# A change to a kernel

A Trainium2 kernel in raw Bass. Each change is traced through the code before it is run; then its result is given, and at the end why.

## The inputs

From the reference program:

~~~python
kernel_name = 'mk_xattn_ffn_d4_seqx_r8_9b6396'
~~~

The reference program's inputs, by name, type and shape:

~~~text
x: float32 [16, 128, 256]
ctx_512: float32 [16, 128, 64]
L0_xattn_Wc: float32 [256, 256]
L0_xattn_bc: float32 [256]
L0_ffn_router_w: float32 [2048, 256]
L0_ffn_router_b: float32 [2048]
L0_ffn_expert_w: float32 [8, 256, 256]
L0_ffn_expert_b: float32 [8, 256]
L1_xattn_Wq: float32 [2048, 256]
L1_xattn_w_kc_q: float32 [16, 128, 192]
L1_xattn_w_kc_kv: float32 [16, 128, 64]
L1_xattn_W_qr: float32 [16, 192, 64]
L1_xattn_W_kr: float32 [16, 64, 64]
L1_xattn_Wo: float32 [256, 2048]
L1_ffn_w_gate: float32 [704, 256]
L1_ffn_w_up: float32 [704, 256]
L1_ffn_w_down: float32 [256, 704]
L1_ffn_up_reorder_index: int32 [256]
L1_ffn_down_reorder_index: int32 [704]
L2_xattn_Wq: float32 [2048, 256]
L2_xattn_w_kc_q: float32 [16, 128, 192]
L2_xattn_w_kc_kv: float32 [16, 128, 64]
L2_xattn_W_qr: float32 [16, 192, 64]
L2_xattn_W_kr: float32 [16, 64, 64]
L2_xattn_Wo: float32 [256, 2048]
L2_ffn_gate_w: float32 [16, 256]
L2_ffn_u: float32 [1024, 256]
L2_ffn_g: float32 [1024, 256]
L2_ffn_d: float32 [256, 1024]
L3_xattn_Wq: float32 [256, 256]
L3_xattn_Wkv_expand: float32 [512, 64]
L3_xattn_Wout: float32 [256, 256]
L3_ffn_gate_w: float32 [256, 16]
L3_ffn_expert_bias: float32 [16]
L3_ffn_shared_gate_w: float32 [256, 128]
L3_ffn_shared_up_w: float32 [256, 128]
L3_ffn_shared_down_w: float32 [128, 256]
L3_ffn_experts_gate_up: float32 [16, 256, 256]
L3_ffn_experts_down: float32 [16, 128, 256]
~~~

## The kernel

This version passes the check below. Parts that the changes do not touch are left out, as marked.

~~~python
from contextlib import ExitStack
import numpy as np
import concourse.bass as bass
from concourse import mybir
F32 = mybir.dt.float32
BF16 = mybir.dt.bfloat16
I32 = mybir.dt.int32
ALU = mybir.AluOpType
ACT = mybir.ActivationFunctionType
AX = mybir.AxisListType
P = 128
TILES = 16
D = 256
KC = D // P
H = 16
# ... lines 16 to 22 left out
FF1 = 704
# ... lines 24 to 26 left out
FP8_MAX = 448.0
# ... lines 28 to 54 left out
        return np.repeat(np.sin(f), 2, axis=-1), np.repeat(np.cos(f), 2, axis=-1)
# ... lines 56 to 66 left out
class Steps:
    def __init__(self, eng, sem, per=0):
        self.eng, self.sem, self.per, self.i, self.k, self.base = eng, sem, per, 0, 0, 0
    def tile(self, i):
        self.i, self.k = i, 0
    def __call__(self, ins):
        self.k += 1
        ins.then_inc(self.sem, 1)
        self.eng.wait_ge(self.sem, self.i * self.per + (self.k + self.base))
    def go(self, ins):
        self.k += 1
        ins.then_inc(self.sem, 1)
        return self.k
    def need(self, k):
        self.eng.wait_ge(self.sem, self.i * self.per + (k + self.base))
    def end(self):
# ... lines 83 to 88 stand in the diff
    return ap.rearrange("p (k a) -> p k a", a=1).to_broadcast([ap.shape[0], ap.shape[1], n])
def build(nc, ins, out, stop=99):
    ctx = ExitStack()
    with ctx:
# ... lines 93 to 95 left out
        def sems(prefix, names):
            made = {n: scope[-1].enter_context(nc.semaphore(prefix + "_" + n)) for n in names.split()}
            owned.extend(made.values())
            return made
        cat, cn = const_layout()
        X = sb("X", [P, TILES, D])
# ... lines 102 to 105 left out
        xn = sb("xn", [P, D])
        xnT = sb("xnT", [P, KC, P])
# ... lines 108 to 113 left out
        vcur = sb("vcur", [P, H * 17])
        st6 = sb("st6", [P, 6])
        mv = sb("mv", [P, 2])
        vr = sb("vr", [P, 1])
        mhalf = sb("mhalf", [P, 1])
        rstd = sb("rstd", [P, 1])
        warm = sb("warm", [P, 1])
# ... lines 121 to 124 left out
        ps = ctx.enter_context(nc.psum_tensor("ps", [P, 8, 512], F32))
# ... lines 126 to 128 left out
        ident, ones, pair = const("ident"), const("ones"), const("pair")
        G = sems("g", "consts x ctx out half wl kv kvt kvs b w bs b3 one3")
        class Arena:
            def __init__(self, at=0):
                self.at = at
            def take(self, n, rows=P):
                a = arena[0:rows, self.at:self.at + n]
                self.at += n
# ... lines 137 to 143 stand in the diff
            dve.sem_inc(S["seen"], 1)
            dve.bn_aggr(mv[:, :], st6[:, :]).then_inc(S["mv"], 1)
# ... lines 146 to 151 stand in the diff
            pool.tensor_tensor(rstd[:, :], vr[:, :], mhalf[:, :], ALU.pow).then_inc(S["rstd"], 1)
        def norm_pe(pe, S, i):
            pe.wait_ge(S["xn"], i + 1)
            for c in range(KC):
                t = pe.transpose(ps[:, 4, c * P:(c + 1) * P], xn[:, c * P:(c + 1) * P], ident)
            t.then_inc(S["xT"], 1)
        def norm_act(act, S, i):
            act.wait_ge(S["xT"], i + 1)
            act.activation(xnT[:, :, :], ps[:, 4, 0:KC * P].rearrange("p (c s) -> p c s", c=KC), ACT.Copy).then_inc(S["xnT"], 1)
        TAIL = "mx sub exp prT prTs pv rden cN cT cTs o xo"
        def softmax_dve(dve, S, i):
            for b in range(4):
                sc = ps[:, b, :].rearrange("p (k t) -> p k t", k=4)
                dve.wait_ge(S["sc"], 4 * i + (b + 1))
# ... lines 166 to 184 left out
            dve.tensor_tensor(row(X, i), ps[:, 7, 0:D], row(X, i), ALU.add).then_inc(S["xo"], 1)
# ... lines 186 to 196 left out
        def weigh_pe(pe, S, i, w, v_of):
# ... lines 198 to 203 left out
            for b in range(4):
                if b < 3:
                    turn(b + 1)
                pe.wait_ge(S["prTs"], 4 * i + (b + 1))
# ... lines 208 to 214 stand in the diff
            for q in range(n // g):
                pe.wait_ge(S["cN"], 4 * i + (4 if n == 2 else 2 * q + 2))
                for k in range(g):
                    c = q * g + k
                    t = pe.transpose(ps[:, 5 + q, k * P:(k + 1) * P], cN[:, c * P:(c + 1) * P], ident)
                t.then_inc(S["cT"], 1)
            for q in range(n // g):
                pe.wait_ge(S["cTs"], (n // g) * i + (q + 1))
# ... lines 223 to 242 stand in the diff
                front(i + 2)
            step(LAST - 1)
            divide_dve(dve, S, LAST, w, cN_of)
            add_out_dve(dve, S, LAST)
            dve.wait_ge(S["xo"], TILES)
        def gpsimd_order(pool, S, front, dst, src):
            def values(i):
# ... lines 250 to 263 stand in the diff
                prT_act(act, S, i, 1)
                exp_act(act, S, i, scale, 3)
                prT_act(act, S, i, 2)
                prT_act(act, S, i, 3)
            def step(i):
# ... lines 269 to 278 stand in the diff
                front(i + 2)
# ... lines 280 to 292 stand in the diff
            scores(LAST)
            project(LAST - 1, True)
            weigh(LAST)
            project(LAST, False)
        NORM = "bn seen mv var rstd xn xT xnT sc dve"
        with nc.Block() as block:
# ... lines 299 to 302 left out
            def _(sp):
                sp.dma_start(C[:, :], ins["consts"]).then_inc(G["consts"], 16)
                sp.dma_start(CTX[:, :, :], ins["ctx"]).then_inc(G["ctx"], 16)
                sp.dma_start(X[:, :, :], ins["x"]).then_inc(G["x"], 16)
# ... lines 307 to 341 left out
        A = Arena(AFTER_A0)
# ... lines 343 to 358 left out
        def split_bias(pool):
            st = Steps(pool, G["bs"])
            pool.memset(ones3, 1.0).then_inc(G["one3"], 1)
            pool.wait_ge(G["b"], 32)
            for k in range(3):
                st(pool.tensor_copy(parts[:, k, :, :], b16))
# ... lines 365 to 374 stand in the diff
            with nc.Block() as block:
                @block.sync
                def _(sp):
                    sp.dma_start(rep, ins["ctx_rep"]).then_inc(S["w"], 16)
                    sp.dma_start(wc, ins["w0c"]).then_inc(S["w"], 16)
                    sp.dma_start(bc, ins["b0c"]).then_inc(S["w"], 16)
                    load_f0(sp)
                @block.gpsimd
                def _(pool):
                    v4 = va.rearrange("p t (g n) -> p t g n", g=4)
                    pool.wait_ge(G["ctx"], 16)
                    pool.memset(v4[:, :, :, 16:17], 1.0).then_inc(S["pl"], 1)
                    for g in range(4):
# ... lines 388 to 408 stand in the diff
                    def scores(i):
                        pe.wait_ge(S["xnT"], i + 1)
                        pe.wait_ge(S["kd"], 2 * i + 2)
                        for j in range(4):
                            r = slice(32 * j, 32 * j + 32)
                            if not first(i):
                                pe.wait_ge(S["cN"], 4 * i + (j - 3))
                            for c in range(2):
                                t = pe.matmul(ps[:, j, c * 256:(c + 1) * 256], xnT[r, c, :],
                                              kcur[r, c * 256:(c + 1) * 256], start=True, stop=True)
                            t.then_inc(S["sc"], 1)
                    def weigh(i):
# ... lines 421 to 428 stand in the diff
            def experts(n):
                return A.take(n * D).rearrange("p (e o) -> p e o", e=n)
            xTs = [xnT[:, :, :], A.take(KC * P).rearrange("p (c s) -> p c s", c=KC)]
# ... lines 432 to 440 left out
            def bc(ap, n):
                return ap.rearrange("p (a o) -> p a o", a=1).to_broadcast([P, n, D])
            def steps(eng, body):
                body(0, 0)
                body(1, 1)
                with eng.Fori(0, (TILES - 4) // 2) as k:
                    for u in range(2):
# ... lines 448 to 455 stand in the diff
                    def body(i, u):
                        if not last(i, 2):
                            norm_pool(pool, S, i + 2)
                        pool.wait_ge(S["m1"], i + 1)
                        if not (type(i) is int and i < 2):
                            pool.wait_ge(S["ce"], E0 * i - E0)
                        pool.sem_inc(S["pl"], 1)
                        pool.tensor_tensor(EX[u], L[u], bc(hi1, E0), ALU.subtract).then_inc(S["sub"], 1)
                        pool.wait_ge(S["ex"], i + 1)
                        pool.sem_inc(S["pl"], 1)
                        pool.tensor_tensor(df, df, ones[:, 0:1].to_broadcast([P, D]), ALU.add).then_inc(S["ex1"], 1)
                        pool.wait_ge(S["mask"], i + 1)
                        pool.wait_ge(S["exps"], i + 1)
                        pool.sem_inc(S["pl"], 1)
# ... lines 470 to 474 left out
                def _(pe):
# ... lines 476 to 493 left out
                    def logits(i, u):
                        pe.wait_ge(S["xnT"], i + 1)
                        def free(q):
# ... lines 497 to 499 left out
                    def outputs(i, u):
                        def free(q):
# ... lines 502 to 523 left out
                            act.sem_inc(S["seen"], 1)
# ... lines 525 to 551 left out
                        dve.sem_inc(S["seen"], 1)
                        dve.bn_aggr(mv[:, :], st6[:, :]).then_inc(S["mv"], 1)
                        dve.wait_ge(S["mv"], i + 1)
                        dve.tensor_scalar(vr[:, :], mv[:, 1:2], EPS, None, ALU.add).then_inc(S["var"], 1)
# ... lines 556 to 559 left out
                        dve.tensor_scalar(xn[:, :], row(X, i), mv[:, 0:1], rstd[:, 0:1], ALU.subtract, ALU.mult).then_inc(S["xn"], 1)
# ... lines 561 to 615 left out
        def latent_attn(layer):
# ... lines 617 to 695 left out
            with nc.Block() as block:
# ... lines 697 to 703 stand in the diff
                            for g in range(G8):
                                pool.wait_ge(S["qp"], G8 * i + (g + 1))
                                if g >= 2:
                                    pool.wait_ge(S["r"], G8 * i + (g - 1))
                                for f in range(2):
                                    t = pool.tensor_tensor(qr2[:, g % 2, f, :, :], qc[:, g % 2, f, :, :], qs[:, g % 2, 1 - f, :, :], ALU.add)
                                t.then_inc(S["qs"], 1)
                    gpsimd_order(pool, S, front, vcur[:, 0:DC + 1], KVA)
                @block.vector
                def _(dve):
                    cN_v = cN[:, :].rearrange("p (a k v d) -> p a k v d", a=2, k=4, v=2)
# ... lines 715 to 721 stand in the diff
                                dve.wait_ge(S["ql"], G8 * i + (g + 1))
                                if g >= 2:
                                    dve.wait_ge(S["qs"], G8 * i + (g - 1))
                                for f in range(2):
                                    dve.tensor_tensor(qc[:, g % 2, f, :, :], q[:, f, :, :], tab("cosq", f), ALU.mult)
                                    t = dve.tensor_tensor(qs[:, g % 2, f, :, :], q[:, f, :, :], tab("sinq", f), ALU.mult)
                                t.then_inc(S["qp"], 1)
                        else:
                            dve.wait_ge(S["r"], 2 * i + 2)
                            dve.tensor_copy(rT[:, 4:8, :], ps[:, 6, :].rearrange("p (m s) -> p m s", m=4)).then_inc(S["rTs"], 1)
                    attn_vector(dve, S, front, lambda i: None, DC + 1, lambda b: cN_v[:, b // 2, :, b % 2, :])
# ... lines 733 to 739 stand in the diff
                    attn_scalar(act, S, front, 1.0, 8)
                @block.tensor
                def _(pe):
# ... lines 743 to 751 left out
                    def rotated(i, g):
                        pe.wait_ge(S["qs"], G8 * i + (g + 1))
                        for k in range(2):
                            for f in range(2):
                                t = pe.matmul(ps[DC * k:DC * k + DC, 6 + g // 4, (g % 4) * P:(g % 4 + 1) * P], dm[:, f, 2 * g + k, :],
# ... lines 757 to 763 stand in the diff
                            for g in range(1, G8):
                                queries(i, g)
                                rotated(i, g - 1)
                            rotated(i, G8 - 1)
                        else:
                            for q in range(2):
                                for k in range(4):
                                    for c in range(KC):
                                        m = 4 * q + k
                                        t = pe.matmul(ps[:, 5 + q, k * P:(k + 1) * P], af[:, c * 1024 + m * P:c * 1024 + (m + 1) * P], xnT[:, c, :],
                                                      start=(c == 0), stop=(c == KC - 1))
                                t.then_inc(S["r"], 1)
                    def scores(i):
                        pe.wait_ge(S["rTs"], 2 * i + 2)
                        pe.wait_ge(S["kc"], i + 1)
                        for a in range(2):
                            if not first(i):
                                pe.wait_ge(S["cN"], 4 * i + (2 * a - 2))
                            for k in range(4):
                                for v in range(2):
                                    r = slice(DC * v, DC * v + DC)
                                    t = pe.matmul(ps[:, 2 * a + v, k * P:(k + 1) * P], rT[r, 4 * a + k, :], kcur[r, 0:P], start=True, stop=True)
                                    if k == 3:
                                        t.then_inc(S["sc"], 1)
# ... lines 788 to 797 stand in the diff
            nat["d"] = A.take(KC * FF1).rearrange("p (c n) -> p c n", c=KC)
            V = A.take(FC1 * D)
            M = A.take(FC1 * D)
            Q = A.take(FC1 * D // 2).bitcast(BF16)
            qT = {n: A.take(KC * FF1 // 2).bitcast(BF16).rearrange("p (c n) -> p c n", c=KC) for n in "gu"}
            qT["d"] = A.take(FC1 * D // 2).bitcast(BF16).rearrange("p (c n) -> p c n", c=FC1)
            ws = {"g": A.take(FF1), "u": A.take(FF1), "d": A.take(D)}
            dg = A.take(FC1 * P)
# ... lines 806 to 809 left out
            xqT = A.take(KC * P // 2).bitcast(BF16).rearrange("p (c s) -> p c s", c=KC)
            sm = A.take(8)
            psb = ps[:, :, :].rearrange("p b n -> p (b n)").bitcast(BF16)
            def quantise(dve, st, dst, v, m):
                st(dve.tensor_scalar(m.bitcast(I32), v.bitcast(I32), 0x7F800000, None, ALU.bitwise_and))
                st(dve.tensor_scalar(m, m, 2.0 ** -6, 1.5 * 2.0 ** 20, ALU.max, ALU.mult))
                st(dve.tensor_tensor(v, v, m, ALU.add))
                return dve.tensor_tensor(dst, v, m, ALU.subtract)
            with nc.Block() as block:
# ... lines 819 to 877 left out
                def _(act):
                    for k, n in enumerate("dgu"):
# ... lines 880 to 882 left out
                        act.activation(ws[n], flat[:, 0:w], ACT.Copy).then_inc(S["bcs"], 1)
                        act.wait_ge(S["qT"], k + 1)
                        if n == "d":
                            act.activation(qT["d"][:, 0:FC1 - 1, :], psb[:, 0:(FC1 - 1) * D].rearrange("p (c n) -> p c n", n=D), ACT.Copy)
                            act.activation(qT["d"][0:FL1, FC1 - 1, :], psb[0:FL1, (FC1 - 1) * D:FC1 * D], ACT.Copy).then_inc(S["qTs"], 1)
                        else:
                            act.activation(qT[n], psb[:, 0:2048].rearrange("p (c n) -> p c n", c=2)[:, :, 0:FF1], ACT.Copy).then_inc(S["qTs"], 1)
                    act.wait_ge(S["qTs"], 3)
            with nc.Block() as block:
                @block.gpsimd
                def _(pool):
                    with pool.Fori(0, TILES) as i:
# ... lines 895 to 931 stand in the diff
                        t.then_inc(S["xqT"], 1)
                        pe.wait_ge(S["xqTs"], i + 1)
                        for q, n in enumerate("gu"):
                            for a, b in ((0, 512), (512, FF1)):
# ... lines 936 to 941 stand in the diff
                            t = pe.transpose(psb[0:h, 5120 + c * P:5120 + (c + 1) * P], Q[:, D + c * P:D + c * P + h], idb)
                        t.then_inc(S["tT"], 1)
                        pe.wait_ge(S["tTs"], 2 * i + 2)
                        for c in range(FC1):
# ... lines 946 to 962 stand in the diff
            with nc.Block() as block:
                @block.gpsimd
                def _(pool):
                    with pool.Fori(0, TILES) as i:
                        norm_pool(pool, S, i)
                @block.vector
                def _(dve):
                    with dve.Fori(0, TILES) as i:
                        norm_dve(dve, None, S, i)
                        dve.wait_ge(S["lg"], i + 1)
                        dve.tensor_copy(row(LG, i), ps[:, 5, 0:E2]).then_inc(S["lgs"], 1)
# ... lines 974 to 989 left out
        def top_two(dve, st, Z, s1, s2, w, m1, m2, top):
            first = const("first").rearrange("p (a e) -> p a e", a=1).to_broadcast([P, TILES, E2])
# ... lines 992 to 1001 left out
        def layer2_ffn():
# ... lines 1003 to 1008 left out
            V, m, eq, gt = (A.take(P) for _ in range(4))
            T, cand, add = (A.take(1).bitcast(I32) for _ in range(3))
# ... lines 1011 to 1099 left out
            with nc.Block() as block:
# ... lines 1101 to 1131 left out
                def _(dve):
                    st = Steps(dve, S["q"], 8)
                    with dve.Fori(0, TILES // GT) as i:
                        st.tile(i)
                        for b in range(8):
                            z = 3 * (b % 2)
                            dve.wait_ge(S["sil"], 8 * i + (b + 1))
# ... lines 1139 to 1142 left out
                        for k in range(GT):
                            dve.wait_ge(S["o"], GT * i + (k + 1))
                            xk = X[:, bass.ds(i * GT + k, 1), :].rearrange("p a n -> p (a n)")
                            dve.tensor_tensor(xk, ps[:, 6 + k % 2, 0:D], xk, ALU.add).then_inc(S["xo"], 1)
# ... lines 1147 to 1153 stand in the diff
            ct = A.take(TILES * P, DC).rearrange("p (t s) -> p t s", t=TILES)
            idb = A.take(P // 2).bitcast(BF16)
            cab = A.take(P).bitcast(BF16).rearrange("p (k t) -> p k t", k=2)
            qT = A.take(KC * P).rearrange("p (c s) -> p c s", c=KC)
            kd = kcur[:, :].rearrange("p (c v s) -> p c v s", c=2, v=2)
            ccur = rT[0:DC, 0, :]
            v17 = vcur[:, :].rearrange("p (h n) -> p h n", h=H)
            with nc.Block() as block:
# ... lines 1162 to 1166 left out
                def _(pool):
                    pool.memset(v17[:, :, 16:17], 1.0).then_inc(S["on"], 1)
# ... lines 1169 to 1174 stand in the diff
                        front(i + 1)
                @block.vector
                def _(dve):
                    dve.tensor_copy(idb, ident).then_inc(S["on"], 1)
                    dve.tensor_copy(cab, const("causal").rearrange("p (a t) -> p a t", a=1).to_broadcast([P, 2, P])).then_inc(S["on"], 1)
                    cN_v = cN[:, 0:D].rearrange("p (c j v d) -> p c j v d", c=2, j=4, v=2)
                    dve.wait_ge(S["on"], 3)
# ... lines 1182 to 1192 stand in the diff
                            act.activation(kd[:, :, v, :], ps[:, 5, KC * P:2 * KC * P].rearrange("p (c s) -> p c s", c=KC), ACT.Copy,
                                           scale=pair[:, v:v + 1]).then_inc(S["kd"], 1)
                    attn_scalar(act, S, front, 0.25, 2)
                @block.tensor
                def _(pe):
# ... lines 1198 to 1204 stand in the diff
                        pe.matmul(ps[:, 6, 0:D], ccur, wv, start=True, stop=True).then_inc(S["v"], 1)
                        pe.wait_ge(S["xnT"], i + 1)
                        for m in range(2):
                            for c in range(KC):
                                pe.matmul(ps[:, 5, m * P:(m + 1) * P], wq[:, c * D + m * P:c * D + (m + 1) * P], xnT[:, c, :], start=(c == 0), stop=(c == KC - 1))
                        for m in range(2):
                            t = pe.matmul(ps[:, 5, (2 + m) * P:(3 + m) * P], wk[:, m * P:(m + 1) * P], ccur, start=True, stop=True)
                        t.then_inc(S["qk"], 1)
                    def scores(i):
                        pe.wait_ge(S["qks"], i + 1)
                        pe.wait_ge(S["kd"], 2 * i + 2)
                        for j in range(4):
# ... lines 1217 to 1219 left out
                            for c in range(2):
                                o = ps[:, j, c * 256:(c + 1) * 256]
                                pe.matmul(o, qT[r, c, :], kcur[r, c * 256:(c + 1) * 256], start=True, stop=False)
                                t = pe.matmul(o, idb, cab, start=False, stop=True)
                            t.then_inc(S["sc"], 1)
# ... lines 1225 to 1231 stand in the diff
            A = Arena()
            gw = A.take(KC * E2)
# ... lines 1234 to 1237 left out
            gu = A.take(KC * E2 * 2 * FF3).rearrange("p (c e n) -> p c e n", c=KC, e=E2)
            dn = A.take(E2 * D).rearrange("p (e n) -> p e n", e=E2)
            sgu = A.take(KC * 2 * FF3).rearrange("p (c n) -> p c n", c=KC)
# ... lines 1241 to 1279 left out
                    def down(i, e):
                        pe.wait_ge(S["h"], NE * i + (e + 1))
                        if e >= 2:
                            pe.wait_ge(S["xo"], NE * i + (e - 1))
                        wt = dn[:, e, :] if e < E2 else sdn
                        for k in range(GT):
                            t = pe.matmul(ps[:, 4 + 2 * (e % 2) + k // 2, (k % 2) * D:(k % 2 + 1) * D], HT[:, e % 2, k * P:(k + 1) * P], wt, start=True, stop=True)
                        t.then_inc(S["o"], 1)
# ... lines 1288 to 1348 left out
        with nc.Block() as block:
            @block.sync
            def _(sp):
                sp.dma_start(out, X[:, :, :]).then_inc(G["out"], 16)
                sp.wait_ge(G["out"], 16)
STOP = 8
def kernel(**inputs):
    import concourse.bacc as _bacc
    from concourse.bass_utils import run_bass_kernel_spmd as _run
    g = {k: np.asarray(v) for k, v in inputs.items()}
# ... lines 1359 to 1361 left out
    a = {"x": g["x"].transpose(1, 0, 2), "consts": const_values(), "ctx": g["ctx_512"].transpose(1, 0, 2)}
# ... lines 1363 to 1369 stand in the diff
    a["b0e"] = g["L0_ffn_expert_b"].reshape(1, -1)
# ... lines 1371 to 1399 left out
~~~

## The check

Each version is built for the chip and then run in the instruction-level simulator with its race detector on. The run must end, and the outputs must be finite and agree with the reference within bounds. A version can fail by a data race, a semaphore race, a deadlock, NaN or inf, wrong values, a read of memory that it has not written, or a refusal by the build. The simulator fills memory that was never written with NaN and refuses most reads of bytes that still belong to an earlier tile.

## Change 1, to the kernel above

~~~diff
--- before.py
+++ after.py
@@ -83,6 +83,8 @@
         assert self.k == self.per, (self.k, self.per)
 def first(i):
     return type(i) is int and i == 0
+def last(i, ahead):
+    return type(i) is int and i + ahead >= TILES
 def row(t, i):
     return t[:, bass.ds(i, 1), :].rearrange("p a n -> p (a n)")
 def cols(ap, n):
@@ -137,7 +139,7 @@
                 assert self.at <= ARN, self.at
                 return a
         LN_STEPS = 1
-        def norm_dve(dve, st, S, i):
+        def norm_dve(dve, st, S, i, turned="xT"):
             xt = row(X, i)
             dve.bn_stats(st6[:, :], xt).then_inc(S["bn"], 1)
             dve.wait_ge(S["bn"], i + 1)
@@ -146,6 +148,8 @@
             dve.wait_ge(S["mv"], i + 1)
             dve.tensor_scalar(vr[:, :], mv[:, 1:2], EPS, None, ALU.add).then_inc(S["var"], 1)
             dve.wait_ge(S["rstd"], i + 1)
+            if not first(i):
+                dve.wait_ge(S[turned], i)
             dve.tensor_scalar(xn[:, :], xt, mv[:, 0:1], rstd[:, 0:1], ALU.subtract, ALU.mult).then_inc(S["xn"], 1)
         def norm_pool(pool, S, i):
             pool.wait_ge(S["var"], i + 1)
@@ -208,7 +212,7 @@
                 for k in range(4):
                     t = pe.matmul(ps[:, b, k * w:(k + 1) * w], prT[:, 4 * b + k, :], v_of(b, k), start=True, stop=True)
                 t.then_inc(S["pv"], 1)
-        def project_pe(pe, S, i, n, wout, free=None, bias=None):
+        def project_pe(pe, S, i, n, wout, free=None):
             g = min(n, 4)
             if free is not None:
                 free()
@@ -223,20 +227,22 @@
                 for k in range(g):
                     c = q * g + k
                     t = pe.matmul(ps[:, 7, 0:D], cT[:, c * P:(c + 1) * P], wout[:, c * D:(c + 1) * D],
-                                  start=(c == 0), stop=(c == n - 1 and bias is None))
-            if bias is not None:
-                t = pe.matmul(ps[:, 7, 0:D], ones[0:1, :], bias, start=False, stop=True)
+                                  start=(c == 0), stop=(c == n - 1))
             t.then_inc(S["o"], 1)
         LAST = TILES - 1
         def attn_vector(dve, S, front, after, w, cN_of):
             def step(i):
+                if not last(i, 2):
+                    norm_dve(dve, None, S, i + 2)
                 divide_dve(dve, S, i, w, cN_of)
                 after(i + 1)
                 softmax_dve(dve, S, i + 1)
                 add_out_dve(dve, S, i)
+            norm_dve(dve, None, S, 0)
             front(0)
             after(0)
             softmax_dve(dve, S, 0)
+            norm_dve(dve, None, S, 1)
             front(1)
             with dve.Fori(0, LAST - 1) as i:
                 step(i)
@@ -250,14 +256,17 @@
                 pool.wait_ge(S["pv"], 4 * i)
                 pool.sem_inc(S["seen2"], 1)
                 pool.tensor_copy(dst, row(src, i)).then_inc(S["vc"], 1)
+            norm_pool(pool, S, 0)
             front(0)
             pool.tensor_copy(dst, src[:, 0, :]).then_inc(S["vc"], 1)
+            norm_pool(pool, S, 1)
             front(1)
             with pool.Fori(0, LAST - 1) as i:
+                norm_pool(pool, S, i + 2)
                 values(i + 1)
                 front(i + 2)
             values(LAST)
-        def attn_scalar(act, S, front, scale, n):
+        def attn_scalar(act, S, front, scale, n, keys=lambda i: None):
             def weigh(i):
                 prT_act(act, S, i, 0)
                 exp_act(act, S, i, scale, 2)
@@ -269,10 +278,18 @@
                 weigh(i)
                 exp_act(act, S, i + 1, scale, 0)
                 exp_act(act, S, i + 1, scale, 1)
+                if not last(i, 2):
+                    norm_act(act, S, i + 2)
                 cT_act(act, S, i, n)
+                if not last(i, 2):
+                    keys(i + 2)
+            norm_act(act, S, 0)
+            keys(0)
             front(0)
             exp_act(act, S, 0, scale, 0)
             exp_act(act, S, 0, scale, 1)
+            norm_act(act, S, 1)
+            keys(1)
             front(1)
             with act.Fori(0, LAST - 1) as i:
                 step(i)
@@ -280,13 +297,16 @@
             step(LAST - 1)
             weigh(LAST)
             cT_act(act, S, LAST, n)
-        def attn_tensor(pe, front, scores, weigh, project):
+        def attn_tensor(pe, S, front, scores, weigh, project):
+            norm_pe(pe, S, 0)
             front(0)
             scores(0)
+            norm_pe(pe, S, 1)
             front(1)
             with pe.Fori(0, LAST - 1) as i:
                 weigh(i)
                 scores(i + 1)
+                norm_pe(pe, S, i + 2)
                 project(i, True)
                 front(i + 2)
             weigh(LAST - 1)
@@ -365,10 +385,10 @@
                 st(pool.tensor_tensor(b16, b16, parts[:, k, :, :], ALU.subtract))
             pool.wait_ge(G["one3"], 1)
         def layer0_attn():
-            S = sems("a0", NORM + " " + TAIL + " w kd pl vc seen2")
+            S = sems("a0", NORM + " " + TAIL + " w kd pl vc seen2 xb")
             A = Arena()
             wc = A.take(KC * D)
-            bc = A.take(D, 1)
+            bc = A.take(D)
             rep = A.take(KC * TILES * P).rearrange("p (c t s) -> p c t s", c=KC, t=TILES)
             va = A.take(TILES * 68).rearrange("p (t n) -> p t n", t=TILES)
             kd = kcur[:, :].rearrange("p (c v s) -> p c v s", c=2, v=2)
@@ -388,21 +408,25 @@
                         pool.tensor_copy(v4[:, :, g, 0:16], CTX[:, :, 16 * g:16 * g + 16]).then_inc(S["pl"], 1)
                     pool.wait_ge(S["pl"], 5)
                     split_bias(pool)
-                    gpsimd_order(pool, S, lambda i: norm_pool(pool, S, i), vcur[:, 0:68], va)
+                    pool.wait_ge(S["w"], 48)
+                    def front(i):
+                        pool.wait_ge(S["xn"], i + 1)
+                        pool.sem_inc(S["seen2"], 1)
+                        pool.tensor_tensor(row(X, i), row(X, i), bc, ALU.add).then_inc(S["xb"], 1)
+                    gpsimd_order(pool, S, front, vcur[:, 0:68], va)
                 @block.vector
                 def _(dve):
                     dve.wait_ge(G["x"], 16)
                     cN_v = cN[:, 0:D].rearrange("p (c j v d) -> p c j v d", c=2, j=4, v=2)
-                    attn_vector(dve, S, lambda i: norm_dve(dve, None, S, i), lambda i: None, 17, lambda b: cN_v[:, :, b, :, :])
+                    attn_vector(dve, S, lambda i: None, lambda i: dve.wait_ge(S["xb"], i + 1), 17, lambda b: cN_v[:, :, b, :, :])
                 @block.scalar
                 def _(act):
                     act.wait_ge(S["w"], 48)
-                    def front(i):
-                        norm_act(act, S, i)
+                    def keys(i):
                         src = rep[:, :, bass.ds(i, 1), :].rearrange("p c a s -> p c (a s)")
                         for v in range(2):
                             act.activation(kd[:, :, v, :], src, ACT.Copy, scale=pair[:, v:v + 1]).then_inc(S["kd"], 1)
-                    attn_scalar(act, S, front, 0.25, 2)
+                    attn_scalar(act, S, lambda i: None, 0.25, 2, keys)
                 @block.tensor
                 def _(pe):
                     pe.wait_ge(S["w"], 48)
@@ -421,8 +445,7 @@
                         pe.wait_ge(S["vc"], i + 1)
                         weigh_pe(pe, S, i, 17,
                                  lambda j, k: vcur[:, 17 * ((8 * (k // 2) + 2 * j) // 4):17 * ((8 * (k // 2) + 2 * j) // 4) + 17])
-                    attn_tensor(pe, lambda i: norm_pe(pe, S, i), scores, weigh,
-                                lambda i, free: project_pe(pe, S, i, 2, wc, None, bc))
+                    attn_tensor(pe, S, lambda i: None, scores, weigh, lambda i, free: project_pe(pe, S, i, 2, wc))
         def layer0_ffn():
             S = sems("f0", "bn seen mv var rstd xn xT xnT lg lgs net m1 d ex sub exps me mask ex1 wt fin ce eo xo pl")
             A = Arena(AFTER_F0)
@@ -448,8 +471,6 @@
                         body(2 * k + (2 + u), u)
                 body(TILES - 2, 0)
                 body(TILES - 1, 1)
-            def last(i, ahead):
-                return type(i) is int and i + ahead >= TILES
             with nc.Block() as block:
                 @block.gpsimd
                 def _(pool):
@@ -697,7 +718,8 @@
                 @block.gpsimd
                 def _(pool):
                     def front(i):
-                        norm_pool(pool, S, i)
+                        if not first(i):
+                            pool.wait_ge(S["sc"], 4 * i)
                         pool.sem_inc(S["seen2"], 1)
                         pool.tensor_copy(kcur[:, 0:P], row(KVT, i)).then_inc(S["kc"], 1)
                         if rot:
@@ -715,7 +737,6 @@
                     def tab(name, f):
                         return const(name, HQ)[:, f * P:(f + 1) * P].rearrange("p (a s) -> p a s", a=1).to_broadcast([HQ, 2, P])
                     def front(i):
-                        norm_dve(dve, None, S, i)
                         if rot:
                             for g in range(G8):
                                 q = ps[0:HQ, 4 + g % 2, :].rearrange("p (f k s) -> p f k s", f=2, k=2)
@@ -733,7 +754,6 @@
                 @block.scalar
                 def _(act):
                     def front(i):
-                        norm_act(act, S, i)
                         for q in range(2 if rot else 1):
                             act.wait_ge(S["r"], G8 * i + (4 * q + 4) if rot else 2 * i + 1)
                             act.activation(rT[:, 4 * q:4 * q + 4, :], ps[:, (6 if rot else 5) + q, :].rearrange("p (m s) -> p m s", m=4), ACT.Copy).then_inc(S["rTs"], 1)
@@ -757,7 +777,6 @@
                                               qr2[:, g % 2, f, k, :], start=(f == 0), stop=(f == 1))
                         t.then_inc(S["r"], 1)
                     def front(i):
-                        norm_pe(pe, S, i)
                         pe.wait_ge(S["xnT"], i + 1)
                         if rot:
                             queries(i, 0)
@@ -788,10 +807,10 @@
                     def weigh(i):
                         pe.wait_ge(S["vc"], i + 1)
                         weigh_pe(pe, S, i, DC + 1, lambda b, k: vcur[:, 0:DC + 1])
-                    attn_tensor(pe, front, scores, weigh,
+                    attn_tensor(pe, S, front, scores, weigh,
                                 lambda i, free: project_pe(pe, S, i, 8, bf, (lambda: pe.wait_ge(S["rTs"], 2 * i + 4)) if free else None))
         def layer1_ffn():
-            S = sems("f1", NORM + " warm dve2 idx wd ga pq qT qTs dg bc bcs ax xq xqT xqTs gu sgu sil ts tq tT tTs o xo")
+            S = sems("f1", NORM + " warm dve2 idx wd ga pq qT qTs dg bc bcs ax xq xqT xqTs gu sgu sil ts tq tT tTs o xo rq hq rs")
             A = Arena()
             idx = A.take(FC1).bitcast(I32)
             nat = {n: A.take(FC1 * D).rearrange("p (c n) -> p c n", c=FC1) for n in "gu"}
@@ -895,37 +914,56 @@
                         norm_pool(pool, S, i)
                 @block.vector
                 def _(dve):
-                    st = Steps(dve, S["dve2"], 17)
+                    rows_, hid, res = Steps(dve, S["rq"], 7), Steps(dve, S["hq"], 9), Steps(dve, S["rs"], 1)
                     xq = Q[:, 0:D]
                     tq = Q[:, D:D + FF1]
                     G_, U_ = GU[:, 0:FF1], GU[:, FF1:2 * FF1]
-                    with dve.Fori(0, TILES) as i:
-                        st.tile(i)
-                        norm_dve(dve, st, S, i)
+                    def rows_in(i):
+                        rows_.tile(i)
+                        norm_dve(dve, None, S, i, "xq")
                         dve.wait_ge(S["xn"], i + 1)
-                        st(dve.tensor_reduce(sm[:, 0:1], xn[:, :], AX.X, ALU.max, apply_absolute_value=True))
-                        st(dve.tensor_scalar(sm[:, 0:1], sm[:, 0:1], 1.0 / FP8_MAX, None, ALU.mult))
-                        st(dve.reciprocal(sm[:, 1:2], sm[:, 0:1]))
-                        st(dve.tensor_scalar(V[:, 0:D], xn[:, :], sm[:, 1:2], None, ALU.mult))
-                        quantise(dve, st, xq, V[:, 0:D], M[:, 0:D]).then_inc(S["xq"], 1)
+                        rows_(dve.tensor_reduce(sm[:, 0:1], xn[:, :], AX.X, ALU.max, apply_absolute_value=True))
+                        rows_(dve.tensor_scalar(sm[:, 0:1], sm[:, 0:1], 1.0 / FP8_MAX, None, ALU.mult))
+                        rows_(dve.reciprocal(sm[:, 1:2], sm[:, 0:1]))
+                        rows_(dve.tensor_scalar(V[:, 0:D], xn[:, :], sm[:, 1:2], None, ALU.mult))
+                        quantise(dve, rows_, xq, V[:, 0:D], M[:, 0:D]).then_inc(S["xq"], 1)
+                        rows_.end()
+                    def gate_up(i):
+                        hid.tile(i)
                         dve.wait_ge(S["gu"], i + 1)
                         dve.scalar_tensor_tensor(G_, ps[:, 0:2, :].rearrange("p b n -> p (b n)")[:, 0:FF1], sm[:, 0:1], ws["g"], ALU.mult, ALU.mult).then_inc(S["sgu"], 1)
-                        st(dve.scalar_tensor_tensor(U_, ps[:, 2:4, :].rearrange("p b n -> p (b n)")[:, 0:FF1], sm[:, 0:1], ws["u"], ALU.mult, ALU.mult))
+                        hid(dve.scalar_tensor_tensor(U_, ps[:, 2:4, :].rearrange("p b n -> p (b n)")[:, 0:FF1], sm[:, 0:1], ws["u"], ALU.mult, ALU.mult))
+                    def hidden(i):
                         dve.wait_ge(S["sil"], i + 1)
-                        st(dve.tensor_tensor(U_, G_, U_, ALU.mult))
-                        st(dve.tensor_reduce(sm[:, 2:3], U_, AX.X, ALU.max, apply_absolute_value=True))
-                        st(dve.tensor_scalar(sm[:, 2:3], sm[:, 2:3], 1.0 / FP8_MAX, None, ALU.mult))
-                        st(dve.reciprocal(sm[:, 3:4], sm[:, 2:3]))
-                        st(dve.tensor_scalar(V[:, 0:FF1], U_, sm[:, 3:4], None, ALU.mult))
-                        quantise(dve, st, tq, V[:, 0:FF1], M[:, 0:FF1]).then_inc(S["tq"], 1)
+                        hid(dve.tensor_tensor(U_, G_, U_, ALU.mult))
+                        hid(dve.tensor_reduce(sm[:, 2:3], U_, AX.X, ALU.max, apply_absolute_value=True))
+                        hid(dve.tensor_scalar(sm[:, 2:3], sm[:, 2:3], 1.0 / FP8_MAX, None, ALU.mult))
+                        hid(dve.reciprocal(sm[:, 3:4], sm[:, 2:3]))
+                        hid(dve.tensor_scalar(V[:, 0:FF1], U_, sm[:, 3:4], None, ALU.mult))
+                        quantise(dve, hid, tq, V[:, 0:FF1], M[:, 0:FF1]).then_inc(S["tq"], 1)
+                    def result(i):
+                        dve.wait_ge(S["tq"], i + 1)
                         dve.wait_ge(S["o"], i + 1)
-                        st(dve.scalar_tensor_tensor(V[:, 0:D], ps[:, 7, 0:D], sm[:, 2:3], ws["d"], ALU.mult, ALU.mult))
+                        res.tile(i)
+                        res(dve.scalar_tensor_tensor(V[:, 0:D], ps[:, 7, 0:D], sm[:, 2:3], ws["d"], ALU.mult, ALU.mult))
                         dve.tensor_tensor(row(X, i), row(X, i), V[:, 0:D], ALU.add).then_inc(S["xo"], 1)
                         dve.wait_ge(S["xo"], i + 1)
-                        st.end()
+                    def step(i):
+                        gate_up(i)
+                        if not first(i):
+                            result(i - 1)
+                        if not last(i, 1):
+                            rows_in(i + 1)
+                        hidden(i)
+                    rows_in(0)
+                    step(0)
+                    with dve.Fori(0, TILES - 2) as i:
+                        step(i + 1)
+                    step(TILES - 1)
+                    result(TILES - 1)
                 @block.tensor
                 def _(pe):
-                    with pe.Fori(0, TILES) as i:
+                    def gate_up(i):
                         pe.wait_ge(S["xq"], i + 1)
                         for c in range(KC):
                             t = pe.transpose(psb[:, 4096 + c * P:4096 + (c + 1) * P], Q[:, c * P:(c + 1) * P], idb)
@@ -936,6 +974,7 @@
                                 for c in range(KC):
                                     t = pe.matmul(ps[:, 2 * q + a // 512, 0:b - a], xqT[:, c, :], qT[n][:, c, a:b], start=(c == 0), stop=(c == KC - 1))
                         t.then_inc(S["gu"], 1)
+                    def down(i):
                         pe.wait_ge(S["tq"], i + 1)
                         for c in range(FC1):
                             h = P if c < FC1 - 1 else FL1
@@ -946,17 +985,31 @@
                             h = P if c < FC1 - 1 else FL1
                             t = pe.matmul(ps[:, 7, 0:D], tqT[0:h, c, :], qT["d"][0:h, c, :], start=(c == 0), stop=(c == FC1 - 1))
                         t.then_inc(S["o"], 1)
+                    gate_up(0)
+                    with pe.Fori(0, TILES - 1) as i:
+                        gate_up(i + 1)
+                        down(i)
+                    down(TILES - 1)
                 @block.scalar
                 def _(act):
-                    act.activation(warm[:, :], warm[:, :], ACT.Silu).then_inc(S["warm"], 1)
-                    with act.Fori(0, TILES) as i:
+                    def rows_in(i):
                         act.wait_ge(S["xqT"], i + 1)
                         act.activation(xqT, psb[:, 4096:4096 + KC * P].rearrange("p (c s) -> p c s", c=KC), ACT.Copy).then_inc(S["xqTs"], 1)
+                    def gate(i):
                         act.wait_ge(S["sgu"], i + 1)
                         act.activation(GU[:, 0:FF1], GU[:, 0:FF1], ACT.Silu).then_inc(S["sil"], 1)
+                    def hidden(i):
                         act.wait_ge(S["tT"], i + 1)
                         act.activation(tqT[:, 0:FC1 - 1, :], psb[:, 5120:5120 + (FC1 - 1) * P].rearrange("p (c s) -> p c s", s=P), ACT.Copy).then_inc(S["tTs"], 1)
                         act.activation(tqT[0:FL1, FC1 - 1, :], psb[0:FL1, 5120 + (FC1 - 1) * P:5120 + FC1 * P], ACT.Copy).then_inc(S["tTs"], 1)
+                    act.activation(warm[:, :], warm[:, :], ACT.Silu).then_inc(S["warm"], 1)
+                    rows_in(0)
+                    with act.Fori(0, TILES - 1) as i:
+                        gate(i)
+                        rows_in(i + 1)
+                        hidden(i)
+                    gate(TILES - 1)
+                    hidden(TILES - 1)
         GT = 4
         GN = GT * P
         def route(layer, S, XT, LG, gw):
@@ -1147,7 +1200,7 @@
                         dve.wait_ge(S["xo"], GT * i + GT)
                         st.end()
         def layer3_attn():
-            S = sems("a3", "seen bn mv var rstd xn xT xnT sc dve " + TAIL + " w kd cc qk qks v vs on")
+            S = sems("a3", "seen bn mv var rstd xn xT xnT sc dve " + TAIL + " w kd cc qk qks v vs on seen2")
             A = Arena()
             wq, wo = A.take(KC * D), A.take(KC * D)
             wk, wv = A.take(D, DC), A.take(D, DC)
@@ -1169,6 +1222,9 @@
                     pool.wait_ge(S["w"], 80)
                     def front(i):
                         norm_pool(pool, S, i)
+                        if not first(i):
+                            pool.wait_ge(S["qk"], i)
+                            pool.sem_inc(S["seen2"], 1)
                         pool.tensor_copy(ccur, row(ct, i)).then_inc(S["cc"], 1)
                     front(0)
                     with pool.Fori(0, TILES - 1) as i:
@@ -1182,11 +1238,10 @@
                     def after(i):
                         dve.wait_ge(S["v"], i + 1)
                         dve.tensor_copy(v17[:, :, 0:16], ps[:, 6, 0:D].rearrange("p (h n) -> p h n", h=H)).then_inc(S["vs"], 1)
-                    attn_vector(dve, S, lambda i: norm_dve(dve, None, S, i), after, 17, lambda b: cN_v[:, :, b, :, :])
+                    attn_vector(dve, S, lambda i: None, after, 17, lambda b: cN_v[:, :, b, :, :])
                 @block.scalar
                 def _(act):
                     def front(i):
-                        norm_act(act, S, i)
                         act.wait_ge(S["qk"], i + 1)
                         act.activation(qT, ps[:, 5, 0:KC * P].rearrange("p (c s) -> p c s", c=KC), ACT.Copy).then_inc(S["qks"], 1)
                         for v in range(2):
@@ -1198,7 +1253,6 @@
                     pe.wait_ge(S["w"], 80)
                     pe.wait_ge(S["on"], 3)
                     def front(i):
-                        norm_pe(pe, S, i)
                         pe.wait_ge(S["cc"], i + 1)
                         if not first(i):
                             pe.wait_ge(S["vs"], i)
@@ -1225,7 +1279,7 @@
                     def weigh(i):
                         pe.wait_ge(S["vs"], i + 1)
                         weigh_pe(pe, S, i, 17, lambda j, k: v17[:, 8 * (k // 2) + 2 * j + k % 2, :])
-                    attn_tensor(pe, front, scores, weigh,
+                    attn_tensor(pe, S, front, scores, weigh,
                                 lambda i, free: project_pe(pe, S, i, 2, wo, (lambda: pe.wait_ge(S["kd"], 2 * i + 4)) if free else None))
         def layer3_ffn():
             S = sems("f3", "seen bn mv var rstd xn xT xnT dve w xt lg lgs ex g u sil h o xo warm")
@@ -1363,7 +1417,7 @@
     ct = g["ctx_512"].transpose(2, 0, 1)
     a["ctx_rep"] = np.repeat(ct.reshape(2, 2, 1, 16, TILES, P), 4, axis=2).reshape(2, P, TILES, P).transpose(1, 0, 2, 3)
     a["w0c"] = rows(g["L0_xattn_Wc"].T)
-    a["b0c"] = g["L0_xattn_bc"][None, :]
+    a["b0c"] = np.broadcast_to(g["L0_xattn_bc"][None, :], (P, D)).copy()
     a["w0r"] = rows(g["L0_ffn_router_w"].reshape(D, E0, D).transpose(2, 1, 0).reshape(D, -1))
     a["b0r"] = g["L0_ffn_router_b"].reshape(D, E0).T.reshape(1, -1)
     a["w0e"] = rows(g["L0_ffn_expert_w"].transpose(2, 0, 1).reshape(D, -1))
~~~

### Trace

1. Hunks in order.
 - A module-level `last`; the local copy in `layer0_ffn` goes.
 - `norm_dve` gains `turned`, a wait before `xn` is rewritten.
 - `project_pe` loses its bias matmul into bank 7.
 - `attn_vector`, `gpsimd_order`, `attn_scalar` and `attn_tensor` call the norm pieces themselves, for tile i+2, earlier in the step; `keys` is new.
 - Layer 0: `bc` becomes [P, D], Pool adds it to X, semaphore `xb`; `b0c` is broadcast on the host.
 - Layers 1 and 2: norm calls leave the fronts; Pool waits on `sc` before rewriting `kcur`.
 - `layer1_ffn`: DVE, PE and ACT software-pipelined over V, M, Q, sm, GU and banks 0-5 and 7; semaphores `rq hq rs`.
 - Layer 3: norms moved; Pool waits on `qk` before rewriting `ccur`.

2. Bias shape and data. `A.take(D, 1)` and `A.take(D)` use the same columns, so space does not grow. The DMA pairs [P, D] with the new [P, D] host array. Three DMAs add 48 to `w`, and Pool waits `S["w"], 48` before reading `bc`. X has arrived, because Pool also waits on `xn`, which DVE issues after `G["x"]`. SBUF operands are legal on Pool. The flags are now `start=(c == 0), stop=(c == n - 1)`, which still close the group.

3. Does the bias land once, and in order? Pool front(i) waits `S["xn"], i + 1`, so both norm reads of row i are over. DVE's `after(i + 1)` waits `xb` at i+2 before `add_out_dve(dve, S, i)`, so row i is already biased. For tile 15, `after(15)` waited for 16. The sum is the old one up to rounding.

4. Norm buffers. `xn` of tile i+2 is written after `S["xT"]` reaches i+2, so the transposes of tile i+1 are finished. `vr` is read by Pool before `rstd`, on which DVE waits. Suspicion: in layer 0 norm_dve(1) is now directly followed by norm_dve(2), so is `mv` or `rstd` overwritten under the read by xn(1)? `bn_aggr` follows a wait on `bn`, whose bn_stats(2) comes after xn(1) on DVE. The Trainium skill's PSUM page says the VectorE queue is strict FIFO, so that wait places xn(1) behind. Pool's rstd(2) waits on `var`, later still.

5. Bank 4 and `xnT`. PE runs scores(i+1), then norm_pe(i+2). Layer 0's scores(i+1) waited `xnT` at i+2, and in the other layers front(i+1) did, so ACT's previous read of bank 4 is over. The rotated layer also uses bank 4 for queries. DVE reads those before `qp`, Pool turns that into `qs`, and PE's `rotated` waits for `qs`; closed before the next norm. ACT rewrites `xnT` after `xT`, which PE raises behind every matmul on the old `xnT`. After norm_pe(i+2), project(i) waits `cTs`, and ACT issues norm_act(i+2) before cT_act(i), so PE is past that read by then. The bank used by `turn` is left out. At startup norm_pe(1), weigh(0) against exp, norm_act(1) keep their old relative order.

6. Deadlock in attention, trip 0. DVE norm(2) needs rstd(2) from Pool's norm_pool(2). Pool gets there after front(1), which needs `xn` at 2 (layer 0) or `sc` at 4, i.e. scores(0) (layers 1 and 2); both come before the loop. ACT does weigh(0), exp of tile 1, then norm_act(2). PE does weigh(0), scores(1), norm_pe(2). scores(1) needs cN(0), which DVE gives after norm(2), a step that needs only `xT` at 2 from norm_pe(1). No cycle. Last loop trip is i=13, norm tile 15; then `last(14, 2)` is true and DVE and ACT skip.

7. What did the late norm wait protect that is now free?
 - `kcur`, layers 1 and 2: Pool waits `sc` at 4i, all four increments of each earlier tile. `qr2` slots 0 and 1 are covered too, since scores(i-1) follows rotated(i-1).
 - `kcur`, layer 0: keys(i+2) follows cT_act(i), which needs PE's `cT`, issued after scores(i+1). For keys(1), exp(0,1) alone would prove only two score groups, but norm_act(1) waits `xT` at 2, behind all of scores(0).
 - `ccur`: front(i) waits `qk` at i; `qk` is on the last matmul reading `ccur`, after the value matmul.
 - Bank 7: project(i+1) follows norm_pe(i+3), which needs xn from the DVE step after add_out(i).
 - Bank 6 in layer 3 keeps `vs`; `rT` is rewritten only after a newer `r`, which PE raises after scores.
 - `qc`/`qs`: norm_dve(i) needed rstd(i), which Pool gives after front(i-1).

8. Layer 1 FFN counts. rows_: four calls plus three in `quantise` make 7. hid: one in gate_up, five in hidden plus three, 9. res: one. These match 7, 9 and 1. DVE's loop runs step(1) to step(14), with steps 0 and 15 outside; result covers 0 to 15.

9. FFN hazards.
 - `sm[:, 0:1]`: rows_in(i+1) rewrites it after G_ and U_ of tile i read it. `hid(...)` waits for U_, and G_ is ahead of it in the FIFO queue.
 - `Q[:, 0:D]`: rewritten after `gu` at i+1, so PE's transposes are over. `Q[:, D:]` in hidden(i) follows result(i-1), which waits `o`.
 - V and M: result waits `tq`; rows_in follows `xo`; norm waits `xq`. hidden(i) rewrites V after the last subtract of rows_in(i+1), with waited DVE operations in between.
 - `sm[:, 2:3]` of i-1 is used by `res`, which is waited before hidden(i) rewrites it.

10. FFN banks. gate_up(i+1) on PE overwrites banks 0-3 after `xq` at i+2, raised behind DVE's G_ and U_ reads. Bank 4 was copied before `xqTs`, bank 5 before `tTs` at 2i. Bank 7 for tile i needs `tq` at i+1, raised after result(i-1). `xqT` is rewritten by ACT after a newer `xqT` signal, behind the old matmuls.

11. FFN deadlock, trip by trip. DVE: rows0, gate_up0, rows1, hidden0, gate_up1, result0, rows2, hidden1. PE: gu0, gu1, down0, gu2, down1. ACT: rows0, gate0, rows1, hidden0, gate1, rows2, hidden1. gu1 needs rows1; hidden0 needs gate0; down0 needs hidden0 on DVE then ACT; result0 needs down0; gu2 needs rows2, after result0. Every need points back. Tail: PE down(15), ACT gate(15) and hidden(15), DVE result(15).

12. Other users of `norm_dve`. `route` waits `S["xT"], i`, zero on the first trip. Layer 3's list has `xT`; the layer 2 list and route's PE lines are left out.

13. Weighing. No fault was found. The riskiest new access is Pool's rewrite of `kcur` now that the norm runs ahead, closed by `pool.wait_ge(S["sc"], 4 * i)`; next is the reuse of V, M and `sm` in the FFN, closed by the `xq`, `tq` and `hq` waits with DVE's FIFO order. What remains is the unprinted `turn` and route lines. The forecast is a pass.

Verdict before the run: it passes the check (chance of passing: 80 in 100).

### Result

The version passed the check.

## Why change 1 passed

A near version deadlocked:

~~~text
DeadlockException: Deadlock detected!
simulate(): machine quiescent with 44 timeline(s) still parked — deadlock:
  core 0 I-3043: parked on SemWait { wait: SyncWait { sync_type: semaphore, id: 203, ant_name: Some("f1_var"), wait_mode: sem_ge_reg, wait_value: None, wait_reg: Some("Pool_tmp_3040") }, receive_overhead_ns: 35 }
  core 0 I-3069: parked on SemWait { wait: SyncWait { sync_type: semaphore, id: 206, ant_name: Some("f1_xT"), wait_mode: sem_ge_reg, wait_value: None, wait_reg: Some("DVE_DVE___fori_3048_i_snap_3051") }, receive_overhead_ns: 7 }
[cut]
~~~

From that version to this one (the hunks that bear on the fault; 3 others are left out):

~~~diff
--- before.py
+++ after.py
@@ -140,5 +140,5 @@
                 return a
         LN_STEPS = 1
-        def norm_dve(dve, st, S, i):
+        def norm_dve(dve, st, S, i, turned="xT"):
             xt = row(X, i)
             dve.bn_stats(st6[:, :], xt).then_inc(S["bn"], 1)
@@ -150,5 +150,5 @@
             dve.wait_ge(S["rstd"], i + 1)
             if not first(i):
-                dve.wait_ge(S["xT"], i)
+                dve.wait_ge(S[turned], i)
             dve.tensor_scalar(xn[:, :], xt, mv[:, 0:1], rstd[:, 0:1], ALU.subtract, ALU.mult).then_inc(S["xn"], 1)
         def norm_pool(pool, S, i):
@@ -915,35 +915,54 @@
                 @block.vector
                 def _(dve):
-                    st = Steps(dve, S["dve2"], 17)
+                    rows_, hid, res = Steps(dve, S["rq"], 7), Steps(dve, S["hq"], 9), Steps(dve, S["rs"], 1)
                     xq = Q[:, 0:D]
                     tq = Q[:, D:D + FF1]
                     G_, U_ = GU[:, 0:FF1], GU[:, FF1:2 * FF1]
-                    with dve.Fori(0, TILES) as i:
-                        st.tile(i)
-                        norm_dve(dve, st, S, i)
+                    def rows_in(i):
+                        rows_.tile(i)
+                        norm_dve(dve, None, S, i, "xq")
                         dve.wait_ge(S["xn"], i + 1)
-                        st(dve.tensor_reduce(sm[:, 0:1], xn[:, :], AX.X, ALU.max, apply_absolute_value=True))
-                        st(dve.tensor_scalar(sm[:, 0:1], sm[:, 0:1], 1.0 / FP8_MAX, None, ALU.mult))
-                        st(dve.reciprocal(sm[:, 1:2], sm[:, 0:1]))
-                        st(dve.tensor_scalar(V[:, 0:D], xn[:, :], sm[:, 1:2], None, ALU.mult))
-                        quantise(dve, st, xq, V[:, 0:D], M[:, 0:D]).then_inc(S["xq"], 1)
+                        rows_(dve.tensor_reduce(sm[:, 0:1], xn[:, :], AX.X, ALU.max, apply_absolute_value=True))
+                        rows_(dve.tensor_scalar(sm[:, 0:1], sm[:, 0:1], 1.0 / FP8_MAX, None, ALU.mult))
+                        rows_(dve.reciprocal(sm[:, 1:2], sm[:, 0:1]))
+                        rows_(dve.tensor_scalar(V[:, 0:D], xn[:, :], sm[:, 1:2], None, ALU.mult))
+                        quantise(dve, rows_, xq, V[:, 0:D], M[:, 0:D]).then_inc(S["xq"], 1)
+                        rows_.end()
+                    def gate_up(i):
+                        hid.tile(i)
                         dve.wait_ge(S["gu"], i + 1)
                         dve.scalar_tensor_tensor(G_, ps[:, 0:2, :].rearrange("p b n -> p (b n)")[:, 0:FF1], sm[:, 0:1], ws["g"], ALU.mult, ALU.mult).then_inc(S["sgu"], 1)
-                        st(dve.scalar_tensor_tensor(U_, ps[:, 2:4, :].rearrange("p b n -> p (b n)")[:, 0:FF1], sm[:, 0:1], ws["u"], ALU.mult, ALU.mult))
+                        hid(dve.scalar_tensor_tensor(U_, ps[:, 2:4, :].rearrange("p b n -> p (b n)")[:, 0:FF1], sm[:, 0:1], ws["u"], ALU.mult, ALU.mult))
+                    def hidden(i):
                         dve.wait_ge(S["sil"], i + 1)
-                        st(dve.tensor_tensor(U_, G_, U_, ALU.mult))
-                        st(dve.tensor_reduce(sm[:, 2:3], U_, AX.X, ALU.max, apply_absolute_value=True))
-                        st(dve.tensor_scalar(sm[:, 2:3], sm[:, 2:3], 1.0 / FP8_MAX, None, ALU.mult))
-                        st(dve.reciprocal(sm[:, 3:4], sm[:, 2:3]))
-                        st(dve.tensor_scalar(V[:, 0:FF1], U_, sm[:, 3:4], None, ALU.mult))
-                        quantise(dve, st, tq, V[:, 0:FF1], M[:, 0:FF1]).then_inc(S["tq"], 1)
+                        hid(dve.tensor_tensor(U_, G_, U_, ALU.mult))
+                        hid(dve.tensor_reduce(sm[:, 2:3], U_, AX.X, ALU.max, apply_absolute_value=True))
+                        hid(dve.tensor_scalar(sm[:, 2:3], sm[:, 2:3], 1.0 / FP8_MAX, None, ALU.mult))
+                        hid(dve.reciprocal(sm[:, 3:4], sm[:, 2:3]))
+                        hid(dve.tensor_scalar(V[:, 0:FF1], U_, sm[:, 3:4], None, ALU.mult))
+                        quantise(dve, hid, tq, V[:, 0:FF1], M[:, 0:FF1]).then_inc(S["tq"], 1)
+                    def result(i):
+                        dve.wait_ge(S["tq"], i + 1)
                         dve.wait_ge(S["o"], i + 1)
-                        st(dve.scalar_tensor_tensor(V[:, 0:D], ps[:, 7, 0:D], sm[:, 2:3], ws["d"], ALU.mult, ALU.mult))
+                        res.tile(i)
+                        res(dve.scalar_tensor_tensor(V[:, 0:D], ps[:, 7, 0:D], sm[:, 2:3], ws["d"], ALU.mult, ALU.mult))
                         dve.tensor_tensor(row(X, i), row(X, i), V[:, 0:D], ALU.add).then_inc(S["xo"], 1)
                         dve.wait_ge(S["xo"], i + 1)
-                        st.end()
+                    def step(i):
+                        gate_up(i)
+                        if not first(i):
+                            result(i - 1)
+                        if not last(i, 1):
+                            rows_in(i + 1)
+                        hidden(i)
+                    rows_in(0)
+                    step(0)
+                    with dve.Fori(0, TILES - 2) as i:
+                        step(i + 1)
+                    step(TILES - 1)
+                    result(TILES - 1)
                 @block.tensor
                 def _(pe):
-                    with pe.Fori(0, TILES) as i:
+                    def gate_up(i):
                         pe.wait_ge(S["xq"], i + 1)
                         for c in range(KC):
~~~

The place most likely to break is the new reuse wait in `norm_dve`. `xn` is turned by PE in the attention layers, but not in the layer 1 FFN. There PE transposes `Q[:, c * P:(c + 1) * P]` and raises `xqT`. The only printed readers of `xn` are DVE's own `tensor_reduce` and `tensor_scalar`. The passing version therefore calls `norm_dve(dve, None, S, i, "xq")`. `xq` is raised by the last operation of `quantise`, after both `xn` reads were waited through `rows_`, so it is a reachable and sufficient signal.

The near version waited on `S["xT"]` there. The printed PE block of that loop never raises it. With a `Fori` index `first(i)` is false, so trip 0 waits for 0 and passes, and trip 1 waits for 1 for ever. The message names DVE on `f1_xT`. Pool on `f1_var` is likely its victim: two `var` increments exist and `norm_pool` on trip 2 wants 3.

The rule comes from the code: a wait needs an instruction that raises that semaphore. The pipelined FFN itself holds because each need points to earlier work: `result(i - 1)` follows `gate_up(i)` on DVE, just as `down(i)` follows `gate_up(i + 1)` on PE.

On a chip. No chip run of this version is shown, and a pass in the simulator leaves that open.

The trace in hindsight. The forecast was right. Step 9 decided it with "norm waits `xq`", and step 11 with its trip order; neither says that `xT` is never raised in this loop, the fault the near version had.

Step 7 is false at the tail: "project(i+1) follows norm_pe(i+3)". `norm_pe` stops at tile 15, so projects 14 and 15 have no such call; the printed cover there is `project_pe`'s wait on `cN`, which DVE meets after the earlier add.

The counts 7, 9 and 1 and the DVE loop range recount correctly. Steps 5 and 12 left `turn` and the lines of `route` open; the pass settles both for the simulator only.

To carry over. When a shared helper gains a wait for buffer reuse, check at each call site that some instruction there raises that semaphore and that it follows the buffer's last reader at that site.
